# Conditioned multi-head self-attention with residual add, as hand-timed engine programs

A Trainium2 kernel in raw Bass, and a series of changes to it. Each change is traced through the code, then its result is given.

The kernel handles 32 groups (8 batches by 4 blocks of four heads), projecting Q, K and V with high and low float32r parts, adding a conditioning bias, and computing softmax attention with its maxima subtracted, then the value bias and the residual. Every piece of work is put into a per-engine list with a planned time; each list is sorted by time and then by insertion index, and that order becomes the engine's program. `step_plan` lays out the TensorE work of one step, in which group t is scored while groups t+1 to t+3 are prepared and group t-1 is finished. ScalarE evacuates banks and takes exponentials, VectorE takes maxima and normalises, GpSimd adds up the exponentials of a group's key blocks, and the sync queue issues the DMAs. Counting semaphores order the engines, and `ring` hands the three `RB` PSUM banks from one turn to the turn three places later.

## The reference

~~~python
import numpy as np
import jax
import jax.numpy as jnp
def _softmax(x, axis=-1):
    return jax.nn.softmax(x, axis=axis)
def _gelu(x):
    return jax.nn.gelu(x, approximate=True)
def _silu(x):
    return jax.nn.silu(x)
def _sigmoid(x):
    return jax.nn.sigmoid(x)
def _layernorm(x, axis=-1, eps=1e-05):
    m = jnp.mean(x, axis=axis, keepdims=True)
    v = jnp.var(x, axis=axis, keepdims=True)
    return (x - m) / jnp.sqrt(v + eps)
def _scatter_add(tgt, idx, src, axis=0):
    return tgt.at[idx].add(src)
def _segment_sum(src, seg, n):
    return jax.ops.segment_sum(src, seg, n)
kernel_name = 'mk_cond_resid_d1_seqx_r2_6301cc'
def setup_inputs(seed: int=0):
    np.random.seed(seed)
    _w = jnp.asarray
    def _rec_inputs():
        import jax
        import jax.numpy as jnp
        _rk = jax.random.key(seed)
        x = -0.0002928 + 1 * jax.random.normal(jax.random.fold_in(_rk, 1), (8, 512, 512), jnp.float32)
        _lenS = 512 - jax.random.randint(jax.random.fold_in(_rk, 7), (8,), 0, max(1, 512 // 4) + 1, jnp.int32)
        _lenS2 = 512 - jax.random.randint(jax.random.fold_in(_rk, 8), (8,), 0, max(1, 512 // 4) + 1, jnp.int32)
        cond_1024 = 0.0061147 + 1.02565 * jax.random.normal(jax.random.fold_in(_rk, 11), (8, 512), jnp.float32)
        return (x, cond_1024)
    x, cond_1024 = _rec_inputs()
    def _L0_cond_setup():
        import jax, jax.numpy as jnp
        import numpy as np
        D_MODEL = 512
        NUM_HEADS = 16
        HEAD_DIM = D_MODEL // NUM_HEADS
        def _split_heads(t):
            B, S, _ = t.shape
            return t.reshape(B, S, NUM_HEADS, HEAD_DIM).transpose(0, 2, 1, 3)
        key = jax.random.key(seed)
        ks = jax.random.split(key, 8)
        B, S = (4, 512)
        scale = 1.0 / np.sqrt(D_MODEL)
        return {'x': jax.random.normal(ks[0], (B, S, D_MODEL), jnp.float32), 'tokens': jax.random.normal(ks[1], (B, 1, D_MODEL), jnp.float32), 'Wq': jax.random.normal(ks[2], (D_MODEL, D_MODEL), jnp.float32) * scale, 'bq': jnp.zeros((D_MODEL,), jnp.float32), 'Wk': jax.random.normal(ks[3], (D_MODEL, D_MODEL), jnp.float32) * scale, 'bk': jnp.zeros((D_MODEL,), jnp.float32), 'Wv': jax.random.normal(ks[4], (D_MODEL, D_MODEL), jnp.float32) * scale, 'bv': jnp.zeros((D_MODEL,), jnp.float32)}
    _L0_cond_all = _L0_cond_setup()
    _L0_cond_in = {k: v for k, v in _L0_cond_all.items() if k in ('Wq', 'bq', 'Wk', 'bk', 'Wv', 'bv')}
    del _L0_cond_all
    return {'x': x, 'cond_1024': cond_1024, 'L0_cond_Wq': _L0_cond_in['Wq'], 'L0_cond_bq': _L0_cond_in['bq'], 'L0_cond_Wk': _L0_cond_in['Wk'], 'L0_cond_bk': _L0_cond_in['bk'], 'L0_cond_Wv': _L0_cond_in['Wv'], 'L0_cond_bv': _L0_cond_in['bv']}
def reference(x, cond_1024, L0_cond_Wq, L0_cond_bq, L0_cond_Wk, L0_cond_bk, L0_cond_Wv, L0_cond_bv):
    import jax
    import jax.numpy as jnp
    def _L0_cond_ref(x, tokens, Wq, bq, Wk, bk, Wv, bv):
        import jax, jax.numpy as jnp
        import numpy as np
        D_MODEL = 512
        NUM_HEADS = 16
        HEAD_DIM = D_MODEL // NUM_HEADS
        def _split_heads(t):
            B, S, _ = t.shape
            return t.reshape(B, S, NUM_HEADS, HEAD_DIM).transpose(0, 2, 1, 3)
        Q = _split_heads(x @ Wq.T + bq)
        K = _split_heads(x @ Wk.T + bk)
        V = _split_heads(x @ Wv.T + bv)
        tQ = _split_heads(tokens @ Wq.T + bq)
        tK = _split_heads(tokens @ Wk.T + bk)
        cQ = Q + tQ
        cK = K + tK
        scores = jnp.einsum('bhqd,bhkd->bhqk', cQ, cK) / jnp.sqrt(jnp.float32(HEAD_DIM))
        attn = jax.nn.softmax(scores, axis=-1)
        out = jnp.einsum('bhqk,bhkd->bhqd', attn, V)
        B, H, S, hd = out.shape
        return out.transpose(0, 2, 1, 3).reshape(B, S, D_MODEL)
    x = x + _L0_cond_ref(x, cond_1024[:, None, :], L0_cond_Wq, L0_cond_bq, L0_cond_Wk, L0_cond_bk, L0_cond_Wv, L0_cond_bv)
    return x
_drawn_inputs = setup_inputs
def setup_inputs(seed=0):
    import zlib
    import numpy as np
    out = dict(_drawn_inputs(seed))
    spreads = {'L0_cond_bq': (0.0, 0.38), 'L0_cond_bk': (0.0, 0.8), 'L0_cond_bv': (0.0, 0.1)}
    factors = {}
    for name, (base, spread) in spreads.items():
        noise = np.random.default_rng([zlib.crc32(name.encode()), seed]).standard_normal(out[name].shape)
        drawn = base * np.exp(spread * noise) if base else spread * noise
        out[name] = jnp.asarray(drawn.astype(out[name].dtype))
    for name, factor in factors.items():
        out[name] = (out[name] * factor).astype(out[name].dtype)
    return out
~~~

## The kernel

This version passes the check below.

~~~python
from contextlib import ExitStack
import concourse.bass as bass
from concourse import mybir
F32 = mybir.dt.float32
F32R = mybir.dt.float32r
ALU = mybir.AluOpType
ACT = mybir.ActivationFunctionType
AXX = mybir.AxisListType.X
P = 128
B, S, D = 8, 512, 512
H, HD = 16, 32
KC = D // P
G = B * KC
NSLOT = 3
NU = 4
SCALE = float(HD) ** -0.5
T = 19.9
MM = 0.213
PV = 0.93
MAX_AT, MAX_EACH = 0.0, 0.97
MT_AT = 17.5
BC_EACH = 0.9
PV01_AT, PV23_AT = 17.4, 8.4
SUM_AT = 8.6
LAST_AT = 6.0
FIRST_MAX = 1.3
INV_AT, INV_EACH = 0.8, 0.95
NORM_AT, NORM_EACH = 13.5, 0.8
EXP_AT = 0.7
EV_AT = 0.8
LO_AT = 0.5
def cond_attention(nc, xT, condT, wqT, wkT, wvT, bqT, bkT, bvT, outT):
    with ExitStack() as ctx:
        def sb(name, shape, dt=F32):
            return ctx.enter_context(nc.sbuf_tensor(name, shape, dt))
        def sem(name):
            return ctx.enter_context(nc.semaphore(name))
        Qs = sb("Qs", [P, NSLOT, 4, S], F32R)
        Ks = sb("Ks", [P, NSLOT, 4, S], F32R)
        Pt = sb("Pt", [P, NU, 4, S])
        A = sb("A", [P, 4, S])
        Wh = sb("Wh", [P, 3, KC, D], F32R)
        Wl = sb("Wl", [P, 3, KC, D], F32R)
        Xh = sb("Xh", [P, 2, KC, S], F32R)
        Xl = sb("Xl", [P, 2, KC, S], F32R)
        V = sb("V", [P, 2, KC, D])
        xr = sb("xr", [P, 2, S])
        hi = sb("hi", [P, 2, S], F32R)
        lo = sb("lo", [P, 2, S], F32R)
        res = sb("res", [P, S])
        rr = sb("rr", [P, S])
        ot = sb("ot", [P, S])
        rc = sb("rc", [P, 16])
        mf = sb("mf", [P, 2, 16])
        mx = sb("mx", [P, 2, 144], F32R)
        ident = sb("ident", [P, P], F32R)
        idf = sb("idf", [P, P])
        ones = sb("ones", [P, HD])
        ef = sb("ef", [P, 4])
        cT = sb("cT", [P, KC, 32])
        sel = sb("sel", [P, B])
        bqk = sb("bqk", [P, 3, KC])
        tb = sb("tb", [P, 2, KC, B])
        bank = [ctx.enter_context(nc.psum_tensor(f"bank{i}", [P, 512], F32)) for i in range(8)]
        MXB = bank[0:2]
        STB = bank[2:4]
        OB = bank[4]
        RB = bank[5:8]
        d_c = sem("d_c")
        d_w = [[sem(f"d_w{i}{kc}") for kc in range(KC)] for i in range(3)]
        d_x0 = [sem(f"d_x0{kc}") for kc in range(KC)]
        d_x = [sem(f"d_x{i}") for i in range(2)]
        d_st = [sem(f"d_st{i}") for i in range(NSLOT)]
        d_res = sem("d_res")
        d_out = sem("d_out")
        p_c = sem("p_c")
        p_a = sem("p_a")
        p_s = sem("p_s")
        a_tc = sem("a_tc")
        t_last = sem("t_last")
        a_w = sem("a_w")
        v_w = sem("v_w")
        a_x = sem("a_x")
        v_x = sem("v_x")
        a_hi = sem("a_hi")
        v_lo = sem("v_lo")
        a_v = sem("a_v")
        a_bc = sem("a_bc")
        a_e = sem("a_e")
        v_c = sem("v_c")
        v_tb = sem("v_tb")
        v_mx = sem("v_mx")
        v_mh = sem("v_mh")
        v_ml = sem("v_ml")
        v_f = sem("v_f")
        t_tb = sem("t_tb")
        t_pj = sem("t_pj")
        t_vj = sem("t_vj")
        t_mx = sem("t_mx")
        t_mt = sem("t_mt")
        t_st = sem("t_st")
        t_pv = sem("t_pv")
        t_l = sem("t_l")
        W_ORDER = [0, 1, 2]
        wdram = [wqT, wkT, wvT]
        prog = {k: [] for k in ("pe", "act", "dve", "pool", "sp")}
        def put(eng, time, body):
            prog[eng].append((time, len(prog[eng]), body))
        ring = []
        def turn(time, done):
            ring.append([time, done, None, None])
            return ring[-1]
        def wait(e, pair):
            if pair is not None:
                e.wait_ge(*pair)
        def hi_done(g, qk):
            return a_hi, 2 * g + qk + 1
        def lo_done(g, qk):
            return v_lo, 2 * g + qk + 1
        def x_ready(b, kc):
            return (a_x, KC * b + kc + 1), (v_x, KC * b + kc + 1)
        def stack_done(g):
            return d_st[g % NSLOT], 16 * 6 * (g // NSLOT + 1)
        def max_unit(g, qc, j):
            return 16 * g + 4 * qc + j + 1
        def st_unit(g, kc, j):
            return 16 * g + 4 * kc + j + 1
        FIN = 5
        def project_qk(g, qk, times, t_evac):
            b, c = divmod(g, KC)
            tn = turn(times[0], lo_done(g, qk))
            terms = [(Wh, Xh), (Wh, Xl), (Wl, Xh)]
            n = 0
            for kc in range(KC):
                for i, (w, x) in enumerate(terms):
                    def mm(e, kc=kc, i=i, w=w, x=x):
                        if kc == 0 and i == 0:
                            wait(e, tn[3])
                        if g == 0:
                            e.wait_ge(a_w, KC * qk + kc + 1)
                            e.wait_ge(v_w, KC * qk + kc + 1)
                        if c == 0:
                            for pair in x_ready(b, kc):
                                e.wait_ge(*pair)
                        m = e.matmul(tn[2][:, :], w[:, qk, kc, c * P:(c + 1) * P], x[:, b % 2, kc, :],
                                     start=(kc == 0 and i == 0), stop=(kc == KC - 1 and i == 2))
                        if kc == KC - 1 and i == 2:
                            m.then_inc(t_pj, 1)
                    put("pe", times[n], mm)
                    n += 1
            def ev_hi(e):
                e.wait_ge(t_pj, 2 * g + qk + 1)
                e.wait_ge(v_tb, KC * (qk + 1))
                if g >= 1:
                    e.wait_ge(*stack_done(g - 1))
                    e.wait_ge(*lo_done(g - 1, qk))
                e.activation(hi[:, qk, :], tn[2][:, :], ACT.Identity, bias=tb[:, qk, c, b:b + 1]).then_inc(a_hi, 1)
            def ev_lo(e):
                e.wait_ge(*hi_done(g, qk))
                if g >= 1:
                    e.wait_ge(*stack_done(g - 1))
                e.scalar_tensor_tensor(lo[:, qk, :], tn[2][:, :], tb[:, qk, c, b:b + 1],
                                       hi[:, qk, :].bitcast(F32), ALU.add, ALU.subtract).then_inc(v_lo, 1)
            put("act", t_evac, ev_hi)
            put("dve", t_evac + LO_AT, ev_lo)
            def stack(e):
                sl = g % NSLOT
                if qk == 0 and g >= NSLOT:
                    e.wait_ge(t_st, st_unit(g - NSLOT, KC - 1, 3))
                dst = (Qs, Ks)[qk]
                rows = ((hi, hi, lo), (hi, lo, hi))[qk]
                e.wait_ge(*hi_done(g, qk))
                for low in (False, True):
                    if low:
                        e.wait_ge(*lo_done(g, qk))
                    for r in range(3):
                        if (rows[r] is lo) != low:
                            continue
                        e.dma_start(dst[32 * r:32 * r + 32, sl, :, :].bitcast(F32),
                                    rows[r][:, qk, :].bitcast(F32)).then_inc(d_st[sl], 16)
            put("sp", t_evac + 1.0, stack)
        def project_v(g, times, t_evac):
            b, c = divmod(g, KC)
            tn = turn(times[0], (a_v, g + 1))
            terms = [(Xh, Wh), (Xl, Wh), (Xh, Wl)]
            n = 0
            for kc in range(KC):
                for i, (x, w) in enumerate(terms):
                    def mm(e, kc=kc, i=i, x=x, w=w):
                        if kc == 0 and i == 0:
                            wait(e, tn[3])
                        if g == 0:
                            e.wait_ge(a_w, KC * 2 + kc + 1)
                            e.wait_ge(v_w, KC * 2 + kc + 1)
                        if c == 0:
                            for pair in x_ready(b, kc):
                                e.wait_ge(*pair)
                        m = e.matmul(tn[2][:, :], x[:, b % 2, kc, c * P:(c + 1) * P], w[:, 2, kc, :],
                                     start=(kc == 0 and i == 0), stop=(kc == KC - 1 and i == 2))
                        if kc == KC - 1 and i == 2:
                            m.then_inc(t_vj, 1)
                    put("pe", times[n], mm)
                    n += 1
            def ev(e):
                e.wait_ge(t_vj, g + 1)
                if b >= 2:
                    e.wait_ge(t_pv, KC * (KC * (b - 2) + 3) + KC)
                e.activation(V[:, b % 2, c, :], tn[2][:, :], ACT.Copy).then_inc(a_v, 1)
            put("act", t_evac, ev)
        def split_x(b, kc, time):
            n = KC * b + kc
            def load(e):
                if n >= KC + 2:
                    e.wait_ge(v_x, n - 1)
                e.dma_start(xr[:, n % 2, :], xT[b, kc * P:(kc + 1) * P, :]).then_inc(d_x[n % 2], 16)
            def ahi(e):
                e.wait_ge(d_x[n % 2], 16 * ((n - KC) // 2 + 1))
                if b >= 2:
                    e.wait_ge(t_pj, 2 * KC * (b - 1))
                    e.wait_ge(t_vj, KC * (b - 1))
                e.activation(Xh[:, b % 2, kc, :], xr[:, n % 2, :], ACT.Copy).then_inc(a_x, 1)
            def vlo(e):
                e.wait_ge(a_x, n + 1)
                e.tensor_tensor(Xl[:, b % 2, kc, :], xr[:, n % 2, :], Xh[:, b % 2, kc, :].bitcast(F32),
                                ALU.subtract).then_inc(v_x, 1)
            put("sp", time - 4.0, load)
            put("act", time, ahi)
            put("dve", time + 0.5, vlo)
        def maxima(g, qc, j, time):
            u = max_unit(g, qc, j)
            ps = MXB[(u - 1) % 2]
            sl = g % NSLOT
            def mm(e):
                if u > 2:
                    e.wait_ge(v_mx, u - 2)
                if qc == 0 and j == 0:
                    e.wait_ge(*stack_done(g))
                e.matmul(ps[:, :], Qs[0:96, sl, j, qc * P:(qc + 1) * P], Ks[0:96, sl, j, :],
                         start=True, stop=True).then_inc(t_mx, 1)
            def red(e):
                e.wait_ge(t_mx, u)
                if g >= 2 and qc == 0 and j == 0:
                    e.wait_ge(v_ml, g - 1)
                e.reduce_max(mf[:, g % 2, 4 * qc + j:4 * qc + j + 1], ps[:, :], AXX).then_inc(v_mx, 1)
            put("pe", time, mm)
            put("dve", time + 0.4, red)
        def spread_maxima(g, time, t_last):
            sl = g % NSLOT
            tn = turn(time, (a_bc, 4 * g + 4))
            def part_hi(e):
                e.wait_ge(v_mx, 16 * (g + 1))
                if g >= 2:
                    e.wait_ge(t_mt, g - 1)
                e.tensor_copy(mx[:, g % 2, 96:112], mf[:, g % 2, :]).then_inc(v_mh, 1)
            def part_lo(e):
                e.wait_ge(v_mh, g + 1)
                e.tensor_tensor(mx[:, g % 2, 112:128], mf[:, g % 2, :], mx[:, g % 2, 96:112].bitcast(F32),
                                ALU.subtract).then_inc(v_ml, 1)
            put("dve", t_last + 0.45, part_hi)
            put("dve", t_last + 0.5, part_lo)
            def mm(e):
                wait(e, tn[3])
                e.wait_ge(v_ml, g + 1)
                e.wait_ge(v_c, 4)
                for qc in range(KC):
                    m = e.matmul(tn[2][:, qc * P:(qc + 1) * P], mx[:, g % 2, 4 * qc:4 * qc + P], ident[:, :],
                                 start=True, stop=True)
                m.then_inc(t_mt, 1)
            put("pe", time, mm)
            for j in range(4):
                def bc(e, j=j):
                    e.wait_ge(t_mt, g + 1)
                    if g >= NSLOT:
                        e.wait_ge(t_st, st_unit(g - NSLOT, KC - 1, 3))
                    e.activation(Qs[96:128, sl, j, :], tn[2][96:128, :], ACT.Copy).then_inc(a_bc, 1)
                put("act", time + 0.4 + BC_EACH * j, bc)
        def scores(g, kc, j, time):
            n = st_unit(g, kc, j)
            ps = STB[(n - 1) % 2]
            sl = g % NSLOT
            u = (KC * g + kc) % NU
            def mm(e):
                if n > 2:
                    e.wait_ge(a_e, n - 2)
                if kc == 0:
                    e.wait_ge(a_bc, 4 * g + j + 1)
                    e.wait_ge(p_c, 5 + NSLOT)
                e.matmul(ps[:, :], Ks[:, sl, j, kc * P:(kc + 1) * P], Qs[:, sl, j, :],
                         start=True, stop=True).then_inc(t_st, 1)
            def ex(e):
                e.wait_ge(t_st, n)
                if j == 0 and g >= 1:
                    e.wait_ge(t_pv, KC * (g - 1) + kc + 1)
                    e.wait_ge(p_a, 3 * (g - 1) + max(kc, 1))
                e.activation(Pt[:, u, j, :], ps[:, :], ACT.Exp, scale=SCALE).then_inc(a_e, 1)
            put("pe", time, mm)
            put("act", time + EXP_AT, ex)
        def sum_keys(g, kc, time):
            def add(e):
                e.wait_ge(a_e, st_unit(g, kc, 3))
                if kc == 1:
                    if g >= 1:
                        e.wait_ge(t_l, g)
                    first = Pt[:, (KC * g) % NU, :, :]
                else:
                    e.wait_ge(p_a, 3 * g + kc - 1)
                    first = A[:, :, :]
                e.tensor_tensor(A[:, :, :], first, Pt[:, (KC * g + kc) % NU, :, :], ALU.add).then_inc(p_a, 1)
            put("pool", time, add)
        def values(g, kc, time):
            b, c = divmod(g, KC)
            if g == G - 1:
                return last_values(kc, time)
            def mm(e):
                if kc == 0:
                    if g >= 1:
                        e.wait_ge(v_f, FIN * (g - 1) + 4)
                e.wait_ge(a_v, KC * b + kc + 1)
                e.wait_ge(a_e, st_unit(g, kc, 3))
                for j in range(4):
                    h = 4 * c + j
                    m = e.matmul(OB[32 * j:32 * j + 32, :], V[:, b % 2, kc, h * HD:(h + 1) * HD],
                                 Pt[:, (KC * g + kc) % NU, j, :], start=(kc == 0), stop=(kc == KC - 1))
                m.then_inc(t_pv, 1)
            put("pe", time, mm)
        def last_values(kc, time):
            def mm(e):
                if kc == 0:
                    e.wait_ge(v_mx, 16 * G)
                e.wait_ge(a_e, st_unit(G - 1, kc, 3))
                for j in range(4):
                    h = H - 4 + j
                    e.matmul(MXB[0][32 * j:32 * j + 32, :], V[:, (B - 1) % 2, kc, h * HD:(h + 1) * HD],
                             Pt[:, (KC * (G - 1) + kc) % NU, j, :], start=(kc == 0), stop=(kc == KC - 1))
                for j in range(4):
                    m = e.matmul(MXB[1][32 * j:32 * j + 32, :], ones[:, :],
                                 Pt[:, (KC * (G - 1) + kc) % NU, j, :], start=(kc == 0), stop=(kc == KC - 1))
                m.then_inc(t_last, 1)
            put("pe", time, mm)
        def finish(g, time, start):
            b, c = divmod(g, KC)
            last = g == G - 1
            tn = [0, None, MXB[1], None] if last else turn(time, (v_f, FIN * g + 1))
            O = MXB[0] if last else OB
            def mm(e):
                wait(e, tn[3])
                e.wait_ge(p_a, 3 * (g + 1))
                e.wait_ge(v_c, 4)
                for j in range(4):
                    m = e.matmul(tn[2][32 * j:32 * j + 32, :], ones[:, :], A[:, j, :], start=True, stop=True)
                m.then_inc(t_l, 1)
            if not last:
                put("pe", time, mm)
            def load(e):
                if g >= 1:
                    e.wait_ge(v_f, FIN * g)
                e.dma_start(res[:, :], xT[b, c * P:(c + 1) * P, :]).then_inc(d_res, 16)
            put("sp", start + 1.0, load)
            def f0(e):
                wait(e, (t_last, KC) if last else (t_l, g + 1))
                if g >= 1:
                    e.wait_ge(v_f, FIN * g)
                e.transpose(rr[:, :], tn[2][:, :]).then_inc(v_f, 1)
            def f1(e):
                e.wait_ge(v_f, FIN * g + 1)
                e.reciprocal(rc[:, :], rr[:, :].rearrange("p (n i) -> p n i", i=32)[:, :, 0]).then_inc(v_f, 1)
            def f2(e):
                e.wait_ge(v_f, FIN * g + 2)
                e.transpose(rr[:, :].rearrange("p (n i) -> p n i", i=32),
                            rc[:, :].unsqueeze(2).to_broadcast([P, 16, 32])).then_inc(v_f, 1)
            def f3(e):
                e.wait_ge(v_f, FIN * g + 3)
                wait(e, (t_last, KC) if last else (t_pv, KC * (g + 1)))
                e.tensor_tensor(rr[:, :], O[:, :], rr[:, :], ALU.mult).then_inc(v_f, 1)
            def f4(e):
                e.wait_ge(v_f, FIN * g + 4)
                e.wait_ge(d_res, 16 * (g + 1))
                if g >= 1:
                    e.wait_ge(d_out, 16 * g)
                e.scalar_tensor_tensor(ot[:, :], rr[:, :], bqk[:, 2, c:c + 1], res[:, :],
                                       ALU.add, ALU.add).then_inc(v_f, 1)
            norm = max(start + NORM_AT, time + INV_AT + INV_EACH * 3)
            for i, f in enumerate((f0, f1, f2, f3, f4)):
                put("dve", time + INV_AT + INV_EACH * i if i < 3 else norm + NORM_EACH * (i - 3), f)
            def store(e):
                e.wait_ge(v_f, FIN * (g + 1))
                e.dma_start(outT[b, c * P:(c + 1) * P, :], ot[:, :]).then_inc(d_out, 16)
            put("sp", norm + 2.0, store)
        T0 = -1000.0
        wraw = [Pt[:, i, :, :] for i in range(3)]
        xraw = Pt[:, 3, :, :]
        def first_loads(e):
            def w(i, kc):
                e.dma_start(wraw[i][:, kc, :], wdram[i][kc * P:(kc + 1) * P, :]).then_inc(d_w[i][kc], 16)
            for kc in range(KC):
                e.dma_start(xraw[:, kc, :], xT[0, kc * P:(kc + 1) * P, :]).then_inc(d_x0[kc], 16)
                w(0, kc)
            e.wait_ge(v_c, 1)
            e.dma_start(cT[:, :, 0:B], condT.rearrange("(k p) b -> p k b", p=P)).then_inc(d_c, 16)
            for i, bias in enumerate((bqT, bkT, bvT)):
                e.dma_start(bqk[:, i, :], bias).then_inc(d_c, 16)
            for i in (1, 2):
                for kc in range(KC):
                    w(i, kc)
        put("sp", T0, first_loads)
        def constants(e):
            e.memset(sel[:, :], 0.0).then_inc(p_s, 1)
            e.wait_ge(p_s, 1)
            for j in range(4):
                e.affine_select(out=sel[:, :], in_=sel[:, :], compare_op=ALU.not_equal, fill=1.0, base=-32 * j,
                                pattern=[[-1, B]], channel_multiplier=1).then_inc(p_s, 1)
                e.wait_ge(p_s, j + 2)
            e.memset(idf[:, :], 0.0).then_inc(p_c, 1)
            e.memset(ef[:, :], 0.0).then_inc(p_c, 1)
            e.wait_ge(p_c, 2)
            e.affine_select(out=idf[:, :], in_=idf[:, :], compare_op=ALU.not_equal, fill=1.0, base=0,
                            pattern=[[-1, P]], channel_multiplier=1).then_inc(p_c, 1)
            e.affine_select(out=ef[:, :], in_=ef[:, :], compare_op=ALU.not_equal, fill=-1.0, base=-96,
                            pattern=[[-1, 4]], channel_multiplier=1).then_inc(p_c, 1)
            e.wait_ge(p_c, 4)
            e.affine_select(out=ef[:, :], in_=ef[:, :], compare_op=ALU.not_equal, fill=-1.0, base=-112,
                            pattern=[[-1, 4]], channel_multiplier=1).then_inc(p_c, 1)
            e.wait_ge(p_c, 5)
            for sl in range(NSLOT):
                e.tensor_copy(Ks[96:128, sl, :, :],
                              ef[96:128, :].unsqueeze(2).to_broadcast([32, 4, S])).then_inc(p_c, 1)
        put("pool", T0, constants)
        def dve_first(e):
            e.memset(cT[:, :, :], 0.0).then_inc(v_c, 1)
            e.memset(ones[:, :], 1.0).then_inc(v_c, 1)
            e.memset(mx[:, :, :].bitcast(F32), 0.0).then_inc(v_c, 1)
            e.wait_ge(p_c, 3)
            e.tensor_copy(ident[:, :], idf[:, :]).then_inc(v_c, 1)
            e.wait_ge(v_c, 4)
        def w_hi(e, i, kc):
            e.wait_ge(d_w[i][kc], 16)
            e.activation(Wh[:, i, kc, :], wraw[i][:, kc, :], ACT.Copy).then_inc(a_w, 1)
        def w_lo(e, i, kc):
            e.wait_ge(a_w, KC * i + kc + 1)
            e.tensor_tensor(Wl[:, i, kc, :], wraw[i][:, kc, :], Wh[:, i, kc, :].bitcast(F32),
                            ALU.subtract).then_inc(v_w, 1)
        def act_first(e):
            for kc in range(KC):
                e.wait_ge(d_x0[kc], 16)
                e.activation(Xh[:, 0, kc, :], xraw[:, kc, :], ACT.Copy).then_inc(a_x, 1)
                w_hi(e, 0, kc)
            for kc in range(KC):
                w_hi(e, 1, kc)
        def dve_splits(e):
            for kc in range(KC):
                e.wait_ge(a_x, kc + 1)
                e.tensor_tensor(Xl[:, 0, kc, :], xraw[:, kc, :], Xh[:, 0, kc, :].bitcast(F32),
                                ALU.subtract).then_inc(v_x, 1)
                w_lo(e, 0, kc)
            for kc in range(KC):
                w_lo(e, 1, kc)
        def bias(qk):
            def add(e):
                e.wait_ge(d_c, 64)
                e.wait_ge(t_tb, 2 * qk + 2)
                for c in range(KC):
                    e.tensor_scalar(tb[:, qk, c, :], tcond[qk][2][:, c * B:(c + 1) * B],
                                    bqk[:, qk, c:c + 1], bqk[:, qk, c:c + 1], ALU.add, ALU.add).then_inc(v_tb, 1)
            return add
        tcond = [turn(T0 + 16.5 + 10 * qk, (v_tb, KC * (qk + 1))) for qk in range(2)]
        part = [rr, ot]
        def cond_bias(qk):
            def mm(e):
                e.wait_ge(d_c, 64)
                for kc in range(KC):
                    e.wait_ge(d_w[qk][kc], 16)
                e.wait_ge(v_c, 4)
                for kc in range(KC):
                    m = e.matmul(STB[qk][32 * kc:32 * kc + 32, :], cT[:, kc, :], wraw[qk][:, kc, :],
                                 start=True, stop=True)
                m.then_inc(t_tb, 1)
            def mm2(e):
                wait(e, tcond[qk][3])
                e.wait_ge(a_tc, qk + 1)
                e.wait_ge(p_s, 5)
                for c in range(KC):
                    m = e.matmul(tcond[qk][2][:, c * B:(c + 1) * B], part[qk][:, c * P:(c + 1) * P], sel[:, :],
                                 start=True, stop=True)
                m.then_inc(t_tb, 1)
            return mm, mm2
        def copy_part(qk):
            def cp(e):
                e.wait_ge(t_tb, 2 * qk + 1)
                e.activation(part[qk][:, :], STB[qk][:, :], ACT.Copy).then_inc(a_tc, 1)
            return cp
        put("dve", T0, dve_first)
        put("dve", T0 + 0.2, dve_splits)
        put("act", T0, act_first)
        for qk in range(2):
            first = T0 + 10.0 * (qk + 1)
            project_qk(0, qk, [first + 0.2 * n for n in range(3 * KC)], first + 7.0)
            put("pe", first + (-0.1 if qk else 6.0), cond_bias(qk)[0])
            put("act", first + 6.1, copy_part(qk))
            put("pe", first + 6.5, cond_bias(qk)[1])
            put("dve", first + 6.5, bias(qk))
        for kc in range(KC):
            put("act", T0 + 28.0 + 0.1 * kc, lambda e, kc=kc: w_hi(e, 2, kc))
            put("dve", T0 + 28.0 + 0.1 * kc, lambda e, kc=kc: w_lo(e, 2, kc))
        def step_plan(t, base):
            fixed = []
            if 0 <= t < G:
                fixed += [(T * n / 16, MM, ("st", n)) for n in range(16)]
            if t == -1:
                fixed += [(FIRST_MAX + 0.62 * n, MM, ("mx", n)) for n in range(16)]
                fixed.append((FIRST_MAX + 11.5, MM, ("mt", 0)))
            elif 0 <= t + 1 < G:
                fixed += [(MAX_AT + MAX_EACH * n, MM, ("mx", n)) for n in range(16)]
                fixed.append((MT_AT, MM, ("mt", 0)))
            if 0 <= t - 1 < G - 1:
                fixed += [(PV23_AT, PV, ("pv", (t - 1, 2))), (PV23_AT, PV, ("pv", (t - 1, 3))),
                          (SUM_AT, PV, ("sum", 0))]
            if 0 <= t < G - 1:
                fixed += [(PV01_AT, PV, ("pv", (t, 0))), (PV01_AT, PV, ("pv", (t, 1)))]
            if t == G - 1:
                fixed += [(LAST_AT + T / 4 * kc, 2 * PV, ("pv", (t, kc))) for kc in range(KC)]
            fixed.sort()
            units = []
            if 0 < t + 2 < G:
                units += [("q", t + 2), ("k", t + 2)]
            units += [("v", g) for g in ((0, 1, 2, 3) if t == -1 else (t + 3,) if 1 <= t < G - 3 else ())]
            fill = [(u, i) for u in units for i in range(3 * KC)]
            now, when = 0.0, {}
            while fixed or fill:
                if fixed and (fixed[0][0] <= now or not fill):
                    at, dur, what = fixed.pop(0)
                    now = max(now, at)
                else:
                    what, dur = fill.pop(0), MM
                when[what] = base + now
                now += dur
            return units, when, base + now
        end = -T
        for t in range(-1, G):
            units, when, end = step_plan(t, max(T * t, end))
            for u in units:
                kind, g = u
                times = [when[u, i] for i in range(3 * KC)]
                if kind == "v":
                    project_v(g, times, times[-1] + EV_AT)
                else:
                    project_qk(g, "qk".index(kind), times, times[-1] + EV_AT)
            if 0 <= t + 1 < G:
                for n in range(16):
                    maxima(t + 1, n // 4, n % 4, when["mx", n])
                spread_maxima(t + 1, when["mt", 0], when["mx", 15])
            if 0 <= t < G:
                for n in range(16):
                    scores(t, n // 4, n % 4, when["st", n])
                for q in range(1, 4 if t < G - 1 else 0):
                    sum_keys(t, q, T * (t + (q + 1) / 4))
            for g in (t - 1, t):
                for kc in range(KC):
                    if ("pv", (g, kc)) in when:
                        values(g, kc, when["pv", (g, kc)])
            if 0 <= t - 1 < G - 1:
                finish(t - 1, when["sum", 0], T * t)
            if t == G - 1:
                finish(t, when["pv", (t, KC - 1)] + PV, T * (t + 0.5))
            for b in range(1, B):
                for kc, (ds, x) in enumerate(((-1, 0.05), (-1, 0.35), (-1, 0.65), (0, 0.05))):
                    if t == KC * (b - 1) + ds:
                        split_x(b, kc, T * (t + x))
        ring.sort(key=lambda r: r[0])
        for n, r in enumerate(ring):
            r[2] = RB[n % 3]
            r[3] = ring[n - 3][1] if n >= 3 else None
        block = ctx.enter_context(nc.Block())
        def run(e, name):
            for _, _, body in sorted(prog[name], key=lambda x: x[:2]):
                body(e)
        @block.tensor
        def _(e):
            run(e, "pe")
        @block.scalar
        def _(e):
            run(e, "act")
        @block.vector
        def _(e):
            run(e, "dve")
        @block.gpsimd
        def _(e):
            run(e, "pool")
        @block.sync
        def _(e):
            run(e, "sp")
            e.wait_ge(d_out, 16 * G)
def kernel(x, cond_1024, L0_cond_Wq, L0_cond_bq, L0_cond_Wk, L0_cond_bk, L0_cond_Wv, L0_cond_bv):
    import numpy as np
    import concourse.bacc as bacc
    from concourse.bass_utils import run_bass_kernel_spmd
    def rows(a):
        return np.ascontiguousarray(np.asarray(a))
    def heads_inner(a):
        a = np.asarray(a)
        return a.reshape(KC, 4, HD, -1).transpose(0, 2, 1, 3).reshape(a.shape)
    arrays = {
        "xT": rows(np.asarray(x).transpose(0, 2, 1)),
        "condT": rows(np.asarray(cond_1024).T),
        "wqT": rows(heads_inner(L0_cond_Wq).T),
        "wkT": rows(heads_inner(L0_cond_Wk).T),
        "wvT": rows(np.asarray(L0_cond_Wv).T),
        "bqT": rows(heads_inner(L0_cond_bq).reshape(KC, P).T),
        "bkT": rows(heads_inner(L0_cond_bk).reshape(KC, P).T),
        "bvT": rows(np.asarray(L0_cond_bv).reshape(KC, P).T),
    }
    nc = bacc.Bacc("TRN2", target_bir_lowering=False, num_devices=1)
    args = [nc.dram_tensor(n, a.shape, mybir.dt.from_np(a.dtype), kind="ExternalInput").ap()
            for n, a in arrays.items()]
    out = nc.dram_tensor("outT", (B, D, S), F32, kind="ExternalOutput").ap()
    cond_attention(nc, *args, out)
    r = run_bass_kernel_spmd(nc, [arrays], core_ids=[0])
    return np.ascontiguousarray(r.results[0]["outT"].transpose(0, 2, 1))
~~~

## The check

Each version is built for the chip and then run in the instruction-level simulator with its race detector on. The run must end, and the outputs must be finite and agree with the reference within bounds. A version can fail by a data race (a PSUM bank conflict among them), a semaphore race, a deadlock, NaN or inf, wrong values, a read of memory that it has not written, or a refusal by the build. The simulator fills memory that was never written with NaN and refuses most reads of bytes that still belong to an earlier tile.

## Change 1, to the kernel above

~~~diff
--- before.py
+++ after.py
@@ -385,7 +385,7 @@
             def store(e):
                 e.wait_ge(v_f, FIN * (g + 1))
                 e.dma_start(outT[b, c * P:(c + 1) * P, :], ot[:, :]).then_inc(d_out, 16)
-            put("sp", norm + 2.0, store)
+            put("sp", start + NORM_AT + 2.0, store)
         T0 = -1000.0
         wraw = [Pt[:, i, :, :] for i in range(3)]
         xraw = Pt[:, 3, :, :]
@@ -462,6 +462,7 @@
                     e.tensor_scalar(tb[:, qk, c, :], tcond[qk][2][:, c * B:(c + 1) * B],
                                     bqk[:, qk, c:c + 1], bqk[:, qk, c:c + 1], ALU.add, ALU.add).then_inc(v_tb, 1)
             return add
+        tpart = [turn(T0 + 16.0 + 10 * qk, (a_tc, qk + 1)) for qk in range(2)]
         tcond = [turn(T0 + 16.5 + 10 * qk, (v_tb, KC * (qk + 1))) for qk in range(2)]
         part = [rr, ot]
         def cond_bias(qk):
~~~

The change schedules each `store` in `finish` from `start + NORM_AT` instead of `norm`, and adds two `tpart` turns to `ring` that no function uses. Two things are to be checked: whether every `RB` bank handed on through `ring` has been read out before its next matmul, and whether no `store` precedes, in the `sp` order, a DMA that its own `v_f` count depends on.

Sorted by time, `ring` begins with `project_qk(0, 0)`, `tpart[0]`, `tcond[0]`, `project_qk(0, 1)`, `tpart[1]`, `tcond[1]`. `r[2] = RB[n % 3]` puts both `tpart` turns, positions 1 and 4, on `RB[1]`, which no matmul has used. `RB[0]` passes from position 0 to 3 under `v_lo >= 1` and to 6 under `v_lo >= 2`; `ev_lo` waits for `hi_done`, so both readers are finished. `RB[2]` passes to 5 under `v_tb >= 4` and to 8 under `v_tb >= 8`, each covering a whole `bias`. Position 7 is the first real user of `RB[1]`; its `a_tc >= 2` is reached in the set-up. Later turns wait for the turn three back.

`store` of group g, in step t = g + 1, sits at `T * t` + 15.5. Its `f4`, placed before `T * t` + 15, needs the `res` load at `T * t` + 1.0 and stores through g - 1, a step earlier. The other Vector work of step t ahead of `f4` needs only `stack_done` through group t + 1, stacked in step t - 1, and `split_x` loads put 4.5 before their `vlo`. The last store ends the list. Every DMA needed is issued earlier.

Verdict: it passes the check.

Result: the version passed the check.

## Change 2, to the kernel above

~~~diff
--- before.py
+++ after.py
@@ -14,16 +14,15 @@
 NSLOT = 3
 NU = 4
 SCALE = float(HD) ** -0.5
-T = 19.9
+T = 19.4
 MM = 0.213
-PV = 0.93
+PV = 1.0
 MAX_AT, MAX_EACH = 0.0, 0.97
 MT_AT = 17.5
 BC_EACH = 0.9
 PV01_AT, PV23_AT = 17.4, 8.4
 SUM_AT = 8.6
 LAST_AT = 6.0
-FIRST_MAX = 1.3
 INV_AT, INV_EACH = 0.8, 0.95
 NORM_AT, NORM_EACH = 13.5, 0.8
 EXP_AT = 0.7
@@ -462,16 +461,18 @@
                     e.tensor_scalar(tb[:, qk, c, :], tcond[qk][2][:, c * B:(c + 1) * B],
                                     bqk[:, qk, c:c + 1], bqk[:, qk, c:c + 1], ALU.add, ALU.add).then_inc(v_tb, 1)
             return add
+        tpart = [turn(T0 + 16.0 + 10 * qk, (a_tc, qk + 1)) for qk in range(2)]
         tcond = [turn(T0 + 16.5 + 10 * qk, (v_tb, KC * (qk + 1))) for qk in range(2)]
         part = [rr, ot]
         def cond_bias(qk):
             def mm(e):
+                wait(e, tpart[qk][3])
                 e.wait_ge(d_c, 64)
                 for kc in range(KC):
                     e.wait_ge(d_w[qk][kc], 16)
                 e.wait_ge(v_c, 4)
                 for kc in range(KC):
-                    m = e.matmul(STB[qk][32 * kc:32 * kc + 32, :], cT[:, kc, :], wraw[qk][:, kc, :],
+                    m = e.matmul(tpart[qk][2][32 * kc:32 * kc + 32, :], cT[:, kc, :], wraw[qk][:, kc, :],
                                  start=True, stop=True)
                 m.then_inc(t_tb, 1)
             def mm2(e):
@@ -486,7 +487,7 @@
         def copy_part(qk):
             def cp(e):
                 e.wait_ge(t_tb, 2 * qk + 1)
-                e.activation(part[qk][:, :], STB[qk][:, :], ACT.Copy).then_inc(a_tc, 1)
+                e.activation(part[qk][:, :], tpart[qk][2][:, :], ACT.Copy).then_inc(a_tc, 1)
             return cp
         put("dve", T0, dve_first)
         put("dve", T0 + 0.2, dve_splits)
@@ -501,13 +502,13 @@
         for kc in range(KC):
             put("act", T0 + 28.0 + 0.1 * kc, lambda e, kc=kc: w_hi(e, 2, kc))
             put("dve", T0 + 28.0 + 0.1 * kc, lambda e, kc=kc: w_lo(e, 2, kc))
-        def step_plan(t, base):
+        def step_plan(t):
             fixed = []
             if 0 <= t < G:
                 fixed += [(T * n / 16, MM, ("st", n)) for n in range(16)]
             if t == -1:
-                fixed += [(FIRST_MAX + 0.62 * n, MM, ("mx", n)) for n in range(16)]
-                fixed.append((FIRST_MAX + 11.5, MM, ("mt", 0)))
+                fixed += [(5.0 + 0.62 * n, MM, ("mx", n)) for n in range(16)]
+                fixed.append((16.0, MM, ("mt", 0)))
             elif 0 <= t + 1 < G:
                 fixed += [(MAX_AT + MAX_EACH * n, MM, ("mx", n)) for n in range(16)]
                 fixed.append((MT_AT, MM, ("mt", 0)))
@@ -531,12 +532,11 @@
                     now = max(now, at)
                 else:
                     what, dur = fill.pop(0), MM
-                when[what] = base + now
+                when[what] = T * t + now
                 now += dur
-            return units, when, base + now
-        end = -T
+            return units, when
         for t in range(-1, G):
-            units, when, end = step_plan(t, max(T * t, end))
+            units, when = step_plan(t)
             for u in units:
                 kind, g = u
                 times = [when[u, i] for i in range(3 * KC)]
~~~

The change moves the `cond_bias` partial product from `STB` to `tpart` banks taken through `ring`, retunes `T` and `PV`, and makes `step_plan` start every step at `T * t`. Two things are to be checked: whether the `scores` of consecutive steps keep their count order in the `pe` and `act` programs, and whether the `tpart` turns leave each `RB` bank with one user at a time.

In step 5, `step_plan` has 67 entries of 0.213 and three of 1.0 due before 17.4, ending at 17.271. Two `pv` entries then run from 17.4 to 19.4, `mt` follows, and `("st", 15)` gets `T * 5` + 19.613. In step 6 `("mx", 0)` is first, so `("st", 0)` gets `T * 6` + 0.213. On paper both are 116.613. In doubles `T * 5` rounds to 97.0 while `T * 6` falls one ulp below 116.4, and the second sum ends one ulp below the first.

So unit 97 sorts before unit 96 on `pe` and, with `EXP_AT` added, on `act`. ScalarE's queue is strict FIFO, as the Trainium skill's page "PSUM — Partial Sum Buffer" states, so the exponential of unit 97 makes the 96th increment of `a_e`. `sum_keys(5, 3)` waits for `a_e` 96 and `p_a` 17, then reads all of `Pt` slot 3, whose j = 3 part unit 96 still has to write.

The `tpart` turns hold: positions 1 and 4 share `RB[1]`, the second waits `a_tc >= 1`, and position 7 waits `a_tc >= 2`. The unordered read of `Pt` remains.

Verdict: it fails with a data race.

Result: the version failed with a data race.

~~~text
RaceCondition: Single-core race (core 0)
READ(Pt) without proper synchronization with prior op WRITE(Pt) which is Activation instruction #173, but this READ is only synchronized with Activation instructions through #172.
Prior Instruction I-6020 : ACT Activation wait:S[t_st]>=96 out=[dt.float32@Pt_set+7680:[[8192, 128], [1, 512]]] in=[dt.float32@bank3_set:[[512, 128], [1, 512]], 0, 0.1767766952966369, 0] func=ActivationFunctionType.Exp  update:S[a_e]++1
Current Instruction I-9800 :  PL TensorTensor wait:S[p_a]>=17 out=[dt.float32@A_set:[[2048, 128], [1, 2048]]] in=[dt.float32@A_set:[[2048, 128], [1, 2048]], dt.float32@Pt_set+6144:[[8192, 128], [1, 2048]]] op=AluOpType.add  update:S[p_a]++1
~~~

## Change 3, to the kernel above

~~~diff
--- before.py
+++ after.py
@@ -14,16 +14,15 @@
 NSLOT = 3
 NU = 4
 SCALE = float(HD) ** -0.5
-T = 19.9
+T = 19.4
 MM = 0.213
-PV = 0.93
+PV = 1.0
 MAX_AT, MAX_EACH = 0.0, 0.97
 MT_AT = 17.5
 BC_EACH = 0.9
 PV01_AT, PV23_AT = 17.4, 8.4
 SUM_AT = 8.6
 LAST_AT = 6.0
-FIRST_MAX = 1.3
 INV_AT, INV_EACH = 0.8, 0.95
 NORM_AT, NORM_EACH = 13.5, 0.8
 EXP_AT = 0.7
@@ -462,6 +461,7 @@
                     e.tensor_scalar(tb[:, qk, c, :], tcond[qk][2][:, c * B:(c + 1) * B],
                                     bqk[:, qk, c:c + 1], bqk[:, qk, c:c + 1], ALU.add, ALU.add).then_inc(v_tb, 1)
             return add
+        tpart = [turn(T0 + 16.0 + 10 * qk, (a_tc, qk + 1)) for qk in range(2)]
         tcond = [turn(T0 + 16.5 + 10 * qk, (v_tb, KC * (qk + 1))) for qk in range(2)]
         part = [rr, ot]
         def cond_bias(qk):
@@ -471,7 +471,7 @@
                     e.wait_ge(d_w[qk][kc], 16)
                 e.wait_ge(v_c, 4)
                 for kc in range(KC):
-                    m = e.matmul(STB[qk][32 * kc:32 * kc + 32, :], cT[:, kc, :], wraw[qk][:, kc, :],
+                    m = e.matmul(tpart[qk][2][32 * kc:32 * kc + 32, :], cT[:, kc, :], wraw[qk][:, kc, :],
                                  start=True, stop=True)
                 m.then_inc(t_tb, 1)
             def mm2(e):
@@ -486,7 +486,7 @@
         def copy_part(qk):
             def cp(e):
                 e.wait_ge(t_tb, 2 * qk + 1)
-                e.activation(part[qk][:, :], STB[qk][:, :], ACT.Copy).then_inc(a_tc, 1)
+                e.activation(part[qk][:, :], tpart[qk][2][:, :], ACT.Copy).then_inc(a_tc, 1)
             return cp
         put("dve", T0, dve_first)
         put("dve", T0 + 0.2, dve_splits)
@@ -501,13 +501,13 @@
         for kc in range(KC):
             put("act", T0 + 28.0 + 0.1 * kc, lambda e, kc=kc: w_hi(e, 2, kc))
             put("dve", T0 + 28.0 + 0.1 * kc, lambda e, kc=kc: w_lo(e, 2, kc))
-        def step_plan(t, base):
+        def step_plan(t):
             fixed = []
             if 0 <= t < G:
                 fixed += [(T * n / 16, MM, ("st", n)) for n in range(16)]
             if t == -1:
-                fixed += [(FIRST_MAX + 0.62 * n, MM, ("mx", n)) for n in range(16)]
-                fixed.append((FIRST_MAX + 11.5, MM, ("mt", 0)))
+                fixed += [(5.0 + 0.62 * n, MM, ("mx", n)) for n in range(16)]
+                fixed.append((16.0, MM, ("mt", 0)))
             elif 0 <= t + 1 < G:
                 fixed += [(MAX_AT + MAX_EACH * n, MM, ("mx", n)) for n in range(16)]
                 fixed.append((MT_AT, MM, ("mt", 0)))
@@ -531,12 +531,11 @@
                     now = max(now, at)
                 else:
                     what, dur = fill.pop(0), MM
-                when[what] = base + now
+                when[what] = T * t + now
                 now += dur
-            return units, when, base + now
-        end = -T
+            return units, when
         for t in range(-1, G):
-            units, when, end = step_plan(t, max(T * t, end))
+            units, when = step_plan(t)
             for u in units:
                 kind, g = u
                 times = [when[u, i] for i in range(3 * KC)]
~~~

The change moves the `cond_bias` partial product to `tpart` banks without waiting on `tpart[qk][3]`, retunes `T` and `PV`, and starts every `step_plan` step at `T * t`. Two things are to be checked: whether a `tpart` bank's earlier contents have been read before `cond_bias` writes it, and whether the `scores` of one step precede those of the next in the `pe` and `act` programs.

Both `tpart` turns, positions 1 and 4 of `ring`, fall on `RB[1]`. `cond_bias(0)[0]` is that bank's first writer. `cond_bias(1)[0]` stands at T0 + 19.9 on `pe`, behind `cond_bias(0)[1]` at T0 + 16.5, whose `e.wait_ge(a_tc, qk + 1)` already holds the queue until `copy_part(0)` has read the bank. Even without `tpart[qk][3]` the contents are read before they are overwritten.

For `scores`, step 5 plans 17.271 of work before 17.4, then two `pv` entries of 1.0, then `mt` at 19.4, so `("st", 15)` gets `T * 5` + 19.613. Step 6 puts `("mx", 0)` first and `("st", 0)` at `T * 6` + 0.213. Both mean 116.613, but in doubles `T * 5` rounds up to 97.0 and `T * 6` lies one ulp under 116.4, which leaves step 6's time one ulp earlier.

Unit 97 therefore precedes unit 96 in `pe` and in `act`. The 96th `a_e` increment comes from unit 97's exponential. `sum_keys(5, 3)`, released by `a_e` 96 and `p_a` 17, reads `Pt` slot 3 while unit 96's exponential into its j = 3 part is unordered against it.

Verdict: it fails with a data race.

Result: the version failed with a data race.

~~~text
RaceCondition: Single-core race (core 0)
READ(Pt) without proper synchronization with prior op WRITE(Pt) which is Activation instruction #173, but this READ is only synchronized with Activation instructions through #172.
Prior Instruction I-6019 : ACT Activation wait:S[t_st]>=96 out=[dt.float32@Pt_set+7680:[[8192, 128], [1, 512]]] in=[dt.float32@bank3_set:[[512, 128], [1, 512]], 0, 0.1767766952966369, 0] func=ActivationFunctionType.Exp  update:S[a_e]++1
Current Instruction I-9799 :  PL TensorTensor wait:S[p_a]>=17 out=[dt.float32@A_set:[[2048, 128], [1, 2048]]] in=[dt.float32@A_set:[[2048, 128], [1, 2048]], dt.float32@Pt_set+6144:[[8192, 128], [1, 2048]]] op=AluOpType.add  update:S[p_a]++1
~~~
